# A change to a kernel

A Trainium2 kernel in Tile. Each change is traced through the code before it is run; then its result is given, and at the end why.

## The inputs

From the reference program:

~~~python
kernel_name = 'mk_xattn_ffn_d1_seqx_r2_6991c6'
~~~

The reference program's inputs, by name, type and shape:

~~~text
x: float32 [4, 1024, 512]
ctx_1024: float32 [4, 1024, 512]
L0_xattn_Wq: float32 [512, 512]
L0_xattn_bq: float32 [512]
L0_xattn_Wk: float32 [512, 512]
L0_xattn_bk: float32 [512]
L0_xattn_Wv: float32 [512, 512]
L0_xattn_bv: float32 [512]
L0_xattn_Wo: float32 [512, 512]
L0_xattn_bo: float32 [512]
L0_ffn_clip_x: float32 [1]
L0_ffn_clip_down: float32 [1]
L0_ffn_w_gate: float32 [1408, 512]
L0_ffn_w_up: float32 [1408, 512]
L0_ffn_w_down: float32 [512, 1408]
~~~

## The kernel

This version passes the check below. Parts that the changes do not touch are left out, as marked.

~~~python
# ... lines 1 to 4 stand in the diff
from concourse import bass_isa, mybir
from concourse.masks import make_identity
# ... lines 7 to 12 stand in the diff
PSUM = bass.MemoryType.PSUM
DRAM = bass.MemoryType.DRAM
P = 128
B, N, C = 4, 1024, 512
NH, D = 16, 32
FF = 1408
NCC = C // P
NIC = FF // P
QB = 256
NQB = N // QB
TEXT = NQB - 1
NT = B * N // P
TB = 512
NTB = B * N // TB
GROUPS = [(i, min(i + 4, NIC)) for i in range(0, NIC, 4)]
RESIDENT = 4
QK_SCALE = 1.0 / math.sqrt(D)
NEG = -1.0e30
EPS = 1e-5
QMAX = 127.0
MAGIC = 1.5 * 2.0**23
@with_exitstack
def kernel_body(ctx: ExitStack, tc: tile.TileContext, x, kv, Wq, bq, Wk, bk, Wv, bv, Wo, bo, clip_x, clip_down, w_gate, w_up, w_down, out):
    nc = tc.nc
    x_tok = x.rearrange("b n c -> (b n) c")
    kv_tok = kv.rearrange("b n c -> (b n) c")
    out_tok = out.rearrange("b n c -> (b n) c")
    cpool = ctx.enter_context(tc.tile_pool(name="cpool", bufs=1))
    small = ctx.enter_context(tc.tile_pool(name="small", bufs=3))
    dram = ctx.enter_context(tc.tile_pool(name="dram", bufs=1, space=DRAM))
    x1_d = dram.tile([B * N, C], F32, tag="x1_d", name="x1_d")
    h_d = [dram.tile([P, NIC, TB], F32, tag=f"h_d{i}", name=f"h_d{i}") for i in range(NTB - RESIDENT)]
    nc.scalar.preload_act_table_set("natural_log_exp_and_others")
    ident = cpool.tile([P, P], F32, tag="ident", name="ident")
    make_identity(nc, ident)
    identb = cpool.tile([P, P], BF16, tag="identb", name="identb")
    nc.vector.tensor_copy(identb, ident)
    ones = cpool.tile([P, P], F32, tag="ones", name="ones")
    nc.gpsimd.memset(ones, 1.0)
    magic_neg = cpool.tile([P, 1], F32, tag="magic_neg", name="magic_neg")
    nc.gpsimd.memset(magic_neg, -MAGIC)
    sig = {}
    for name, clip in (("x", clip_x), ("h", clip_down)):
        c = cpool.tile([P, 1], F32, tag=f"sig_{name}", name=f"sig_{name}")
        nc.scalar.dma_start(c, clip.partition_broadcast(P))
        nc.scalar.activation(c, c, AF.Exp, scale=-1.0)
        nc.vector.tensor_scalar_add(c, c, 1.0)
        nc.vector.reciprocal(c, c)
        sig[name] = c
    mv2 = cpool.tile([P, NT, 2], F32, tag="mv2", name="mv2")
    mx2 = cpool.tile([P, NT], F32, tag="mx2", name="mx2")
    mn2 = cpool.tile([P, NT], F32, tag="mn2", name="mn2")
    wgT = cpool.tile([P, NCC, FF], BF16, tag="wgT", name="wgT")
# ... lines 66 to 71 stand in the diff
        t = small.tile([P, n], F32, tag=f"rs_t{n}", name=f"t_{name}")
        r = small.tile([P, n], F32, tag=f"rs_r{n}", name=f"r_{name}")
        nc.vector.tensor_scalar_add(v, var, EPS)
        nc.scalar.activation(s, v, AF.Ln)
        nc.scalar.activation(s, s, AF.Exp, scale=-0.5)
        nc.vector.tensor_mul(t, s, s)
        nc.vector.tensor_mul(t, t, v)
        nc.vector.tensor_scalar(t, t, -0.5, 1.5, ALU.mult, ALU.add)
        nc.vector.tensor_mul(r, t, s)
        return r
    def quantise_rows(w, q, scale, n, name):
        rcp = small.tile([P, 1], F32, tag="q_rcp", name=f"rcp_{name}")
        nc.vector.tensor_reduce(scale, w, AX.X, ALU.max, apply_absolute_value=True)
        nc.vector.tensor_scalar_mul(scale, scale, 1.0 / QMAX)
        nc.vector.reciprocal(rcp, scale)
        nc.vector.tensor_scalar(w, w, rcp, -QMAX - 1.0, ALU.mult, ALU.max)
        nc.vector.tensor_scalar(w, w, QMAX, MAGIC, ALU.min, ALU.add)
        nc.vector.tensor_scalar_add(q, w, -MAGIC)
    def tensor_scale(amax_p, name):
        amax = small.tile([P, 1], F32, tag="ts_amax", name=f"amax_{name}")
        nc.gpsimd.partition_all_reduce(amax, amax_p, P, bass_isa.ReduceOp.max)
        scale = cpool.tile([P, 1], F32, tag=f"scale_{name}", name=f"scale_{name}")
        rcp = cpool.tile([P, 1], F32, tag=f"rcp_{name}", name=f"rcp_{name}")
        nc.vector.tensor_mul(scale, sig[name], amax)
        nc.vector.tensor_scalar_mul(scale, scale, 1.0 / QMAX)
        nc.vector.reciprocal(rcp, scale)
        return scale, rcp
    with ExitStack() as actx:
        ap = actx.enter_context(tc.tile_pool(name="ap", bufs=1))
        qp = actx.enter_context(tc.tile_pool(name="qp", bufs=4))
# ... lines 102 to 108 stand in the diff
        def load_block(src, c, tag, bufs=1):
            t = ld.tile([P, 2, C], F32, tag=tag, name=f"{tag}_{c}", bufs=bufs)
            nc.sync.dma_start(t, src[c * QB : (c + 1) * QB, :].rearrange("(t p) c -> p t c", p=P))
            return t
        W = {name: ap.tile([P, NCC, C], F32, tag=name, name=f"{name}_sb") for name in ("Wk", "Wv", "Wq", "Wo")}
        onesb = ap.tile([P, P], BF16, tag="onesb", name="onesb")
        nc.vector.memset(onesb, 1.0)
        idle = ps_mm.tile([P, 512], F32, tag="mm", name="idle")
        rhs = onesb.unsqueeze(1).to_broadcast([P, 4, P])
        for _ in range(24):
            nc.tensor.matmul(idle.rearrange("p (a b) -> p a b", a=4), onesb, rhs, start=True, stop=True)
        cb0 = load_block(kv_tok, 0, "cb")
        for name, w in (("Wk", Wk), ("Wv", Wv)):
            for ci in range(NCC):
                nc.sync.dma_start(W[name][:, ci, :], w[ci * P : (ci + 1) * P, :])
        xb0 = load_block(x_tok, 0, "xb")
        for name, w in (("Wq", Wq), ("Wo", Wo)):
            nc.sync.dma_start(W[name], w.rearrange("(c p) f -> p c f", p=P))
        brow = ap.tile([3 * NCC, P], F32, tag="brow", name="brow")
        for i, bias in enumerate((bq, bk, bv)):
            nc.scalar.dma_start(brow[i * NCC : (i + 1) * NCC, :], bias.rearrange("(c p) -> c p", p=P))
        bo_b = ap.tile([P, C], F32, tag="bo_b", name="bo_b")
        nc.scalar.dma_start(bo_b, bo.partition_broadcast(P))
        bqk = ap.tile([P, 3 * NCC], F32, tag="bqk", name="bqk")
        def columns_of_biases():
            pb = ps_mm.tile([P, 512], F32, tag="mm", name="pb")
            nc.tensor.matmul(pb[:, : 3 * NCC], brow, ident[: 3 * NCC, : 3 * NCC], start=True, stop=True)
            nc.vector.tensor_scalar_mul(bqk[:, :NCC], pb[:, :NCC], QK_SCALE)
            nc.vector.tensor_copy(bqk[:, NCC:], pb[:, NCC : 3 * NCC])
        def output_bias():
            bvr = wk2.tile([P, NCC, P], F32, tag="wst", name="bvr", bufs=1)
            nc.vector.tensor_copy(bvr, bqk[:, 2 * NCC :].unsqueeze(2).to_broadcast([P, NCC, P]))
            pb = ps_mm.tile([P, 512], F32, tag="mm", name="pbo")
            for cc in range(NCC):
                nc.tensor.matmul(pb, bvr[:, cc, :], W["Wo"][:, cc, :], start=(cc == 0), stop=(cc == NCC - 1))
            nc.vector.tensor_tensor(bo_b, pb, bo_b, ALU.add)
# ... lines 145 to 147 left out
        NMB = 4
# ... lines 149 to 151 left out
        Q, K, V = {}, {}, {}
        cbs, xbs = {0: cb0}, {0: xb0}
        def transposed(src, c, what):
            t = wk2.tile([P, NCC, QB], F32, tag="tT", name=f"{what}T_{c}", bufs=1)
            for i in range(2):
                pt = ps_mm.tile([P, NCC, P], F32, tag="mm", name=f"pt_{what}_{c}_{i}")
                for cc in range(NCC):
                    nc.tensor.transpose(pt[:, cc, :], src[:, i, cc * P : (cc + 1) * P], ident)
                nc.scalar.copy(t[:, :, i * P : (i + 1) * P], pt)
                yield t
        def project_rows(dst, w, b, rhs, scale, c):
            for co in range(0, NCC, 2):
                pk = ps_mm.tile([P, 2, QB], F32, tag="mm", name=f"pp_{c}_{co}")
                for a in range(2):
                    for ci in range(NCC):
                        lhs = W[w][:, ci, (co + a) * P : (co + a + 1) * P]
                        nc.tensor.matmul(pk[:, a, :], lhs, rhs[:, ci, :], start=(ci == 0), stop=(ci == NCC - 1))
                for a in range(2):
# ... lines 170 to 216 stand in the diff
        class Block:
            def __init__(self, b, qb):
                self.b, self.qb, self.c = b, qb, b * NQB + qb
                self.text = qb == TEXT
                self.keys = [b * NQB + k for k in range(NQB)] if self.text else [self.c]
                self.n = f"{b}_{qb}"
            def begin(self):
                self.oT = wk2.tile([P, NCC, QB], F32, tag="oT", name=f"oT_{self.n}", bufs=OUTS)
        class Unit:
            def __init__(self, block, g, part, parts):
                self.k, self.g, self.part, self.parts = block, g, part, parts
                self.n = f"{block.n}_{g}_{part}"
        state = {}
        def pair(name):
            return ps_sc.tile([P, 2, 2, QB], F32, tag="sc", name=name)
        def maxima(u):
            k, g = u.k, u.g
            q = Q[k.c]
            if u.part == 0:
                state[k.n, g] = small.tile([P, 2, 2, 2, 2], F32, tag="nmh", name=f"nmh_{u.n}", bufs=4)
            nmh = state[k.n, g]
            prs = [pair(f"s_{u.n}_{h}") for h in range(2)]
            if not k.text:
                for i in range(2):
                    for j in range(4):
                        nc.tensor.matmul(
                            prs[j // 2][:, j % 2, i, :], q[rows_of(j), g, i * P : (i + 1) * P], K[k.c][rows_of(j), g, :], start=True, stop=True
                        )
                for h in range(2):
                    nc.vector.tensor_reduce(nmh[:, h, :, :, 0], prs[h], AX.X, ALU.max, negate=True)
            else:
                i, half = u.part // 2, u.part % 2
                n = 2 * QB - (P if half and i == 0 else 0)
                for kk in range(2):
                    w = min(QB, n - kk * QB)
                    for j in range(4):
                        nc.tensor.matmul(
                            prs[j // 2][:, j % 2, kk, :w],
                            q[rows_of(j), g, i * P : (i + 1) * P],
                            K[k.keys[2 * half + kk]][rows_of(j), g, :w],
                            start=True,
                            stop=True,
                        )
                for h in range(2):
                    s = prs[h].rearrange("p j k q -> p j (k q)")
                    if half:
# ... lines 263 to 269 stand in the diff
                nm = small.tile([P, 4, 2], F32, tag="nm", name=f"nm_{u.n}")
                nc.vector.tensor_tensor(nm, nmh[:, :, :, 0], nmh[:, :, :, 1], ALU.min)
            else:
                nm = nmh[:, :, :, 0]
            nm = nm.rearrange("p j i -> p i j")
            nm2 = nm2s[turn[0] % NMB]
# ... lines 276 to 288 stand in the diff
            q = Q[k.c]
            prs = [pair(f"t_{u.n}_{h}") for h in range(2)]
            for j in range(4):
                rhs = nmT[j * D : j * D + 2, :].unsqueeze(1).to_broadcast([2, 2, QB])
                nc.tensor.matmul(prs[j // 2][:, j % 2, :, :], onesb[j * D : j * D + 2, :], rhs, start=True, stop=False)
            diag = k.text and u.part == TEXT
            for n in range(2):
                cols = slice(P, QB) if diag and n else slice(0, QB)
                for j in range(4):
                    nc.tensor.matmul(
                        prs[j // 2][:, j % 2, n, cols], kc[rows_of(j), g, n * P : (n + 1) * P], q[rows_of(j), g, cols], start=False, stop=(n == 1)
                    )
# ... lines 301 to 306 stand in the diff
                    nc.gpsimd.affine_select(out=d, in_=d, compare_op=ALU.is_ge, fill=0.0, base=0, pattern=[[0, 4], [1, P]], channel_multiplier=-1)
            u.pT = pT
            if u.part == 0:
                state["sum", k.n, g] = wk2.tile([P, 4, QB], F32, tag="sp", name=f"sp_{u.n}")
            sp = state["sum", k.n, g]
            for n in range(2):
                cols = slice(P, QB) if diag and n else slice(0, QB)
                if u.part == 0 and n == 0:
                    continue
                a = pT[:, :, 0, :] if u.part == 0 else sp[:, :, cols]
                nc.gpsimd.tensor_tensor(sp[:, :, cols], a, pT[:, :, n, cols], ALU.add)
        def values(u):
            k, g = u.k, u.g
            if u.part == 0:
                state["av"] = ps_av.tile([P, 2, QB], F32, tag="av", name=f"av_{u.n}")
            av = state["av"]
            diag = k.text and u.part == TEXT
            last = u.part == u.parts - 1
            va = V[k.keys[u.part]]
            for n in range(2):
                cols = slice(P, QB) if diag and n else slice(0, QB)
                for j in range(4):
                    nc.tensor.matmul(
                        av[rows_of(j), 0, cols],
                        va[:, n, g * P + j * D : g * P + (j + 1) * D],
                        u.pT[:, j, n, cols],
                        start=(u.part == 0 and n == 0),
                        stop=(last and n == 1),
                        tile_position=(0, j * D),
                        skip_group_check=True,
                    )
            if last:
                sp = state.pop(("sum", k.n, g))
                for j in range(4):
                    nc.tensor.matmul(
                        av[rows_of(j), 1, :], ones[:, :D], sp[:, j, :], start=False, stop=True, tile_position=(0, j * D), skip_group_check=True
                    )
# ... lines 344 to 493 stand in the diff
    hp = ctx.enter_context(tc.tile_pool(name="hp", bufs=RESIDENT))
    ps_g = ctx.enter_context(tc.tile_pool(name="ps_g", bufs=2, space=PSUM))
    ps_u = ctx.enter_context(tc.tile_pool(name="ps_u", bufs=2, space=PSUM))
    ps_t = ctx.enter_context(tc.tile_pool(name="ps_t", bufs=2, space=PSUM))
    ps_o = ctx.enter_context(tc.tile_pool(name="ps_o", bufs=2, space=PSUM))
    NTT = TB // P
    mean = fp.tile([P, NT], F32, tag="mean", name="mean")
    nc.vector.tensor_copy(mean, mv2[:, :, 0])
    rstd = rstd_of(mv2[:, :, 1], NT, "ln2")
    nc.vector.tensor_sub(mx2, mx2, mean)
    nc.vector.tensor_sub(mn2, mean, mn2)
    nc.vector.tensor_max(mx2, mx2, mn2)
    nc.vector.tensor_mul(mx2, mx2, rstd)
    amax_x = small.tile([P, 1], F32, tag="amax_p", name="amax_x")
    nc.vector.tensor_reduce(amax_x, mx2, AX.X, ALU.max)
# ... lines 509 to 513 left out
    def load_x1(tb, tag):
        t = f2.tile([P, NTT, C], F32, tag=tag, name=f"{tag}_{tb}")
        nc.sync.dma_start(t, x1_d[tb * TB : (tb + 1) * TB, :].rearrange("(t p) c -> p t c", p=P))
        return t
    def quantised_x(tb):
        xt = load_x1(tb, "xt")
        for t in range(NTT):
            n = tb * NTT + t
            nc.vector.tensor_scalar(xt[:, t, :], xt[:, t, :], mean[:, n : n + 1], ax[:, n : n + 1], ALU.subtract, ALU.mult)
        nc.vector.tensor_scalar(xt, xt, -QMAX - 1.0, QMAX, ALU.max, ALU.min)
        q = f2.tile([P, NTT, C], BF16, tag="xq", name=f"xq_{tb}")
        nc.vector.tensor_scalar(q, xt, MAGIC, -MAGIC, ALU.add, ALU.add)
        qT = f2.tile([P, NCC, TB], BF16, tag="xqT", name=f"xqT_{tb}")
        for cc in range(NCC):
            pt = ps_t.tile([P, TB], BF16, tag="tr", name=f"ptx_{tb}_{cc}")
            for t in range(NTT):
                nc.tensor.transpose(pt[:, t * P : (t + 1) * P], q[:, t, cc * P : (cc + 1) * P], identb)
            nc.scalar.copy(qT[:, cc, :], pt)
        return qT
    wdT = fp.tile([P, NIC, C], BF16, tag="wdT", name="wdT")
    sd = fp.tile([P, NCC], F32, tag="sd", name="sd")
    def down_unit(hc):
# ... lines 536 to 538 left out
        quantise_rows(w, q, sd[:, hc : hc + 1], FF, f"d_{hc}")
        for i0, i1 in GROUPS:
            n = i1 - i0
            pt = ps_t.tile([P, 4, P], BF16, tag="tr", name=f"ptd_{hc}_{i0}")
            for i in range(n):
                nc.tensor.transpose(pt[:, i, :], q[:, (i0 + i) * P : (i0 + i + 1) * P], identb)
            nc.scalar.copy(wdT[:, i0:i1, hc * P : (hc + 1) * P], pt[:, :n, :])
# ... lines 546 to 548 left out
    for tb in range(NTB):
        qT = nxt
        h = hp.tile([P, NIC, TB], F32, tag="h", name=f"h_{tb}")
        for ic in range(NIC):
            pg = ps_g.tile([P, TB], F32, tag="pg", name=f"pg_{tb}_{ic}")
            pu = ps_u.tile([P, TB], F32, tag="pu", name=f"pu_{tb}_{ic}")
            for ps, w in ((pg, wgT), (pu, wuT)):
                for cc in range(NCC):
                    nc.tensor.matmul(ps, w[:, cc, ic * P : (ic + 1) * P], qT[:, cc, :], start=(cc == 0), stop=(cc == NCC - 1))
            s = f3.tile([P, TB], F32, tag="silu", name=f"silu_{tb}_{ic}")
            nc.scalar.activation(s, pg, AF.Silu, scale=sg[:, ic : ic + 1])
            nc.vector.scalar_tensor_tensor(h[:, ic, :], pu, su[:, ic : ic + 1], s, ALU.mult, ALU.mult)
            for n, (i0, i1) in enumerate(GROUPS):
                if ic == i1 - 1:
                    col = tb * len(GROUPS) + n
                    nc.vector.tensor_reduce(hmax[:, col : col + 1], h[:, i0:i1, :], AX.XY, ALU.max, apply_absolute_value=True)
            if ic == NIC // 2 and tb + 1 < NTB:
# ... lines 566 to 572 left out
    amax_h = small.tile([P, 1], F32, tag="amax_p", name="amax_h")
    nc.vector.tensor_reduce(amax_h, hmax, AX.X, ALU.max)
    scale_h, rcp_h = tensor_scale(amax_h, "h")
    srow = fp.tile([P, C], F32, tag="srow", name="srow")
    psr = ps_o.tile([P, C], F32, tag="po", name="psr")
# ... lines 578 to 582 left out
    for tb in list(range(len(h_d), NTB)) + list(range(len(h_d))):
# ... lines 584 to 588 left out
        xr = load_x1(tb, "xt")
# ... lines 590 to 595 left out
        for t in range(NTT):
            po = ps_o.tile([P, C], F32, tag="po", name=f"pd_{tb}_{t}")
# ... lines 598 to 620 left out
def kernel(**inputs):
# ... lines 622 to 628 left out
    for name in _INS:
        a = _np.ascontiguousarray(inputs[name])
        arrays[f"in_{name}_dram"] = a
        args.append(nc.dram_tensor(f"in_{name}_dram", a.shape, _mybir.dt.from_np(a.dtype), kind="ExternalInput").ap())
    args.append(nc.dram_tensor("out_0_dram", (B, N, C), F32, kind="ExternalOutput").ap())
# ... lines 634 to 637 left out
~~~

## The check

Each version is built for the chip and then run in the instruction-level simulator with its race detector on. The run must end, and the outputs must be finite and agree with the reference within bounds. A version can fail by a data race, a semaphore race, a deadlock, NaN or inf, wrong values, a read of memory that it has not written, or a refusal by the build. The simulator fills memory that was never written with NaN and refuses most reads of bytes that still belong to an earlier tile. Tile gives a tile its slot at its first write; tiles of one tag take their slots in the order in which the code first writes them, while other ready work may be reordered; a deadlock over slots is found when the kernel is built.

## Change 1, to the kernel above

~~~diff
--- before.py
+++ after.py
@@ -1,4 +1,5 @@
 import math
+from collections import deque
 from contextlib import ExitStack
 import concourse.bass as bass
 import concourse.tile as tile
@@ -7,6 +8,7 @@
 from concourse._compat import with_exitstack
 F32 = mybir.dt.float32
 BF16 = mybir.dt.bfloat16
+I8 = mybir.dt.int8
 AF = mybir.ActivationFunctionType
 ALU = mybir.AluOpType
 AX = mybir.AxisListType
@@ -66,6 +68,8 @@
     wuT = cpool.tile([P, NCC, FF], BF16, tag="wuT", name="wuT")
     sg = cpool.tile([P, NIC], F32, tag="sg", name="sg")
     su = cpool.tile([P, NIC], F32, tag="su", name="su")
+    eps = cpool.tile([P, 1], F32, tag="eps", name="eps")
+    nc.gpsimd.memset(eps, EPS)
     def rstd_of(var, n, name):
         v = small.tile([P, n], F32, tag=f"rs_v{n}", name=f"v_{name}")
         s = small.tile([P, n], F32, tag=f"rs_s{n}", name=f"s_{name}")
@@ -102,7 +106,7 @@
         kp = actx.enter_context(tc.tile_pool(name="kp", bufs=7))
         ld = actx.enter_context(tc.tile_pool(name="ld", bufs=1))
         wk2 = actx.enter_context(tc.tile_pool(name="wk2", bufs=2))
-        nmp = actx.enter_context(tc.tile_pool(name="nmp", bufs=4))
+        nmp = actx.enter_context(tc.tile_pool(name="nmp", bufs=5))
         ps_sc = actx.enter_context(tc.tile_pool(name="ps_sc", bufs=3, space=PSUM))
         ps_av = actx.enter_context(tc.tile_pool(name="ps_av", bufs=1, space=PSUM))
         ps_mm = actx.enter_context(tc.tile_pool(name="ps_mm", bufs=1, space=PSUM))
@@ -170,47 +174,95 @@
                     bias = bqk[:, b + co + a : b + co + a + 1]
                     nc.scalar.activation(dst[:, co + a, :], pk[:, a, :], AF.Identity, bias=bias, scale=scale)
                 yield
-        def project_kv(c):
-            for cT in transposed(cbs.pop(c), c, "c"):
-                yield
-            if c == 0:
-                columns_of_biases()
-            if c + 1 < B * NQB:
-                cbs[c + 1] = load_block(kv_tok, c + 1, "cb")
-            K[c] = kp.tile([P, NCC, QB], F32, tag="kT", name=f"kT_{c}")
-            yield from project_rows(K[c], "Wk", NCC, cT, 1.0, c)
-            V[c] = kp.tile([P, 2, C], F32, tag="va", name=f"va_{c}")
-            for i in range(2):
-                pv = ps_mm.tile([P, 512], F32, tag="mm", name=f"pv_{c}_{i}")
-                for ci in range(NCC):
-                    nc.tensor.matmul(pv, cT[:, ci, i * P : (i + 1) * P], W["Wv"][:, ci, :], start=(ci == 0), stop=(ci == NCC - 1))
-                nc.scalar.copy(V[c][:, i, :], pv)
-                yield
-        def project_q(c, then):
-            xb = xbs.pop(c)
+        class Job:
+            def __init__(self, kind, c, then):
+                self.kind, self.c, self.then = kind, c, then
+                self.small, self.big = 0, 0
+                self.bigs = 4 if kind == "kv" else 2
+            def run_small(self):
+                src = cbs[self.c] if self.kind == "kv" else xbs[self.c]
+                if self.small == 0:
+                    if self.kind == "q":
+                        while not ready.get(self.c):
+                            background.popleft()()
+                    self.T = wk2.tile([P, NCC, QB], F32, tag="tT", name=f"{self.kind}T_{self.c}")
+                i = self.small
+                pt = ps_mm.tile([P, NCC, P], F32, tag="mm", name=f"pt_{self.kind}_{self.c}_{i}")
+                for cc in range(NCC):
+                    nc.tensor.transpose(pt[:, cc, :], src[:, i, cc * P : (cc + 1) * P], ident)
+                nc.scalar.copy(self.T[:, :, i * P : (i + 1) * P], pt)
+                self.small += 1
+                if self.kind == "kv" and self.c == 0 and self.small == 2:
+                    columns_of_biases()
+                if self.small == 2 and self.then is not None:
+                    if self.kind == "kv":
+                        cbs[self.then] = load_block(kv_tok, self.then, "cb")
+                    else:
+                        xbs[self.then] = load_block(x_tok, self.then, "xb")
+                        normalise(self.then)
+            def rows(self, dst, w, b, scale, co):
+                pk = ps_mm.tile([P, 2, QB], F32, tag="mm", name=f"pp_{self.kind}_{self.c}_{co}")
+                for a in range(2):
+                    for ci in range(NCC):
+                        lhs = W[w][:, ci, (co + a) * P : (co + a + 1) * P]
+                        nc.tensor.matmul(pk[:, a, :], lhs, self.T[:, ci, :], start=(ci == 0), stop=(ci == NCC - 1))
+                for a in range(2):
+                    bias = bqk[:, b + co + a : b + co + a + 1]
+                    nc.scalar.activation(dst[:, co + a, :], pk[:, a, :], AF.Identity, bias=bias, scale=scale)
+            def run_big(self):
+                c, i = self.c, self.big
+                if self.kind == "q":
+                    if i == 0:
+                        Q[c] = qp.tile([P, NCC, QB], F32, tag="qT", name=f"qT_{c}")
+                    self.rows(Q[c], "Wq", 0, QK_SCALE, 2 * i)
+                elif i < 2:
+                    if i == 0:
+                        K[c] = kp.tile([P, NCC, QB], F32, tag="kT", name=f"kT_{c}")
+                    self.rows(K[c], "Wk", NCC, 1.0, 2 * i)
+                else:
+                    i -= 2
+                    if i == 0:
+                        V[c] = kp.tile([P, 2, C], F32, tag="va", name=f"va_{c}")
+                    pv = ps_mm.tile([P, 512], F32, tag="mm", name=f"pv_{c}_{i}")
+                    for ci in range(NCC):
+                        nc.tensor.matmul(pv, self.T[:, ci, i * P : (i + 1) * P], W["Wv"][:, ci, :], start=(ci == 0), stop=(ci == NCC - 1))
+                    nc.scalar.copy(V[c][:, i, :], pv)
+                self.big += 1
+        background = deque()
+        ready = {}
+        def normalise(c):
             st = small.tile([P, 2, 6], F32, tag="st", name=f"st_{c}")
             mv = small.tile([P, 2, 2], F32, tag="mv", name=f"mv_{c}")
-            for i in range(2):
-                nc.vector.bn_stats(st[:, i, :], xb[:, i, :])
-                nc.vector.bn_aggr(mv[:, i, :], st[:, i, :])
-            r = rstd_of(mv[:, :, 1], 2, f"ln1_{c}")
-            for i in range(2):
-                nc.vector.tensor_scalar(xb[:, i, :], xb[:, i, :], mv[:, i, 0:1], r[:, i : i + 1], ALU.subtract, ALU.mult)
-            for yT in transposed(xb, c, "y"):
-                yield
-            if then is not None:
-                xbs[then] = load_block(x_tok, then, "xb")
-            Q[c] = qp.tile([P, NCC, QB], F32, tag="qT", name=f"qT_{c}")
-            yield from project_rows(Q[c], "Wq", 0, yT, QK_SCALE, c)
+            s = small.tile([P, 2], F32, tag="ln_s", name=f"ln_s_{c}")
+            t = small.tile([P, 2], F32, tag="ln_t", name=f"ln_t_{c}")
+            xb = xbs[c]
+            def statistics():
+                for i in range(2):
+                    nc.vector.bn_stats(st[:, i, :], xb[:, i, :])
+                    nc.vector.bn_aggr(mv[:, i, :], st[:, i, :])
+            def deviation():
+                nc.scalar.activation(s, mv[:, :, 1], AF.Ln, bias=eps)
+                nc.scalar.activation(s, s, AF.Exp, scale=-0.5)
+                v = mv[:, :, 1]
+                nc.gpsimd.tensor_scalar_add(v, v, EPS)
+                nc.gpsimd.tensor_tensor(t, s, s, ALU.mult)
+                nc.gpsimd.tensor_tensor(t, t, v, ALU.mult)
+                nc.gpsimd.tensor_scalar(t, t, -0.5, 1.5, ALU.mult, ALU.add)
+                nc.gpsimd.tensor_tensor(s, s, t, ALU.mult)
+            def apply():
+                for i in range(2):
+                    nc.vector.tensor_scalar(xb[:, i, :], xb[:, i, :], mv[:, i, 0:1], s[:, i : i + 1], ALU.subtract, ALU.mult)
+                ready[c] = True
+            background.extend((statistics, deviation, apply))
+        normalise(0)
         NC_ = B * NQB
         Q_ORDER = list(range(NC_ - 3)) + [NC_ - 1, NC_ - 3, NC_ - 2]
-        KV_STEPS, Q_STEPS = [1, 1, 4, 4, 4, 4], [1, 1, 4, 4]
+        SMALL, BIG = 1, 4
         def all_projections():
             order = []
             for c in range(NC_ - 3):
                 order += [("kv", c), ("q", c)]
-            order += [("kv", NC_ - 3), ("kv", NC_ - 2), ("q", NC_ - 1), ("kv", NC_ - 1), ("q", NC_ - 3), ("q", NC_ - 2)]
-            return order
+            return order + [("kv", NC_ - 3), ("kv", NC_ - 2), ("q", NC_ - 1), ("kv", NC_ - 1), ("q", NC_ - 3), ("q", NC_ - 2)]
         def rows_of(j):
             return slice(j * D, (j + 1) * D)
         OUTS = 3
@@ -263,7 +315,7 @@
                         nc.vector.tensor_tensor(s[:, :, n - P : n], s[:, :, n - P : n], mask.unsqueeze(1).to_broadcast([P, 2, P]), ALU.add)
                     nc.vector.tensor_reduce(nmh[:, h, :, i, half], s[:, :, :n], AX.X, ALU.max, negate=True)
         turn = [0]
-        def shifts(u):
+        def minus_maxima(u):
             k, g = u.k, u.g
             nmh = state.pop((k.n, g)).rearrange("p h j i s -> p (h j) i s")
             if k.text:
@@ -276,13 +328,16 @@
             turn[0] += 1
             nc.vector.tensor_copy(nm2[:, :, :, 0], nm)
             nc.vector.tensor_tensor(nm2[:, :, :, 1], nm, nm2[:, :, :, 0], ALU.subtract)
+            u.nm2 = nm2
+        def shifts(u):
+            k, g, nm2 = u.k, u.g, u.nm2
             pt = ps_mm.tile([P, QB], BF16, tag="mm", name=f"pn_{u.n}")
             for i in range(2):
                 nc.tensor.transpose(pt[:, i * P : (i + 1) * P], nm2[:, i, :, :].rearrange("p j d -> p (j d)"), identb)
             nmT = nmp.tile([P, QB], BF16, tag="nmT", name=f"nmT_{u.n}")
             nc.scalar.copy(nmT, pt)
             state["T", k.n, g] = nmT
-        def weights(u):
+        def weights(u, between):
             k, g = u.k, u.g
             nmT = state["T", k.n, g]
             kc = K[k.keys[u.part]]
@@ -301,6 +356,8 @@
             pT = wk2.tile([P, 4, 2, QB], F32, tag="pT", name=f"pT_{u.n}")
             for h in range(2):
                 nc.scalar.activation(pT[:, 2 * h : 2 * h + 2], prs[h], AF.Exp)
+                if h == 0:
+                    between()
             if diag:
                 for n in range(2):
                     d = pT[:, :, n, n * P : (n + 1) * P]
@@ -344,150 +401,236 @@
                 if g == 0:
                     k.begin()
                 avs = small.tile([P, 2, QB], F32, tag="avs", name=f"avs_{u.n}", bufs=2)
-                nc.scalar.copy(avs, av)
-                nc.vector.reciprocal(avs[:, 1, :], avs[:, 1, :])
-                nc.vector.tensor_tensor(k.oT[:, g, :], avs[:, 0, :], avs[:, 1, :], ALU.mult)
+                oT = k.oT
+                def quotient():
+                    nc.vector.reciprocal(avs[:, 1, :], avs[:, 1, :])
+                    nc.gpsimd.tensor_tensor(oT[:, g, :], avs[:, 0, :], avs[:, 1, :], ALU.mult)
+                return avs, av, quotient
+        later = []
         class Output:
             def __init__(self, k):
-                self.k, self.xr, self.i, self.po = k, None, 0, None
+                self.k, self.xr, self.i, self.po, self.biased = k, None, 0, None, False
             def load(self):
                 if self.xr is None:
                     self.xr = load_block(x_tok, self.k.c, "xr", bufs=2)
+                    later.append(self.add_bias)
+            def add_bias(self):
+                if not self.biased:
+                    self.biased = True
                     nc.gpsimd.tensor_tensor(self.xr, self.xr, bo_b.unsqueeze(1).to_broadcast([P, 2, C]), ALU.add)
             def products(self, po, i, ccs):
                 for cc in ccs:
                     nc.tensor.matmul(po, self.k.oT[:, cc, i * P : (i + 1) * P], W["Wo"][:, cc, :], start=(cc == 0), stop=(cc == NCC - 1))
             def take(self, po, i):
+                self.add_bias()
                 xr, t0 = self.xr, 2 * self.k.c
                 nc.vector.tensor_tensor(xr[:, i, :], po, xr[:, i, :], ALU.add)
-                st = small.tile([P, 6], F32, tag="st2", name=f"st2_{self.k.n}_{i}")
-                nc.vector.bn_stats(st, xr[:, i, :])
-                nc.vector.bn_aggr(mv2[:, t0 + i, :], st)
+                name = f"st2_{self.k.n}_{i}"
+                def statistics():
+                    st = small.tile([P, 6], F32, tag="st2", name=name)
+                    nc.vector.bn_stats(st, xr[:, i, :])
+                    nc.vector.bn_aggr(mv2[:, t0 + i, :], st)
+                    nc.vector.tensor_reduce(mx2[:, t0 + i : t0 + i + 1], xr[:, i, :], AX.X, ALU.max)
+                    nc.vector.tensor_reduce(mn2[:, t0 + i : t0 + i + 1], xr[:, i, :], AX.X, ALU.min)
                 if i == 1:
-                    nc.vector.tensor_reduce(mx2[:, t0 : t0 + 2], xr, AX.X, ALU.max)
-                    nc.vector.tensor_reduce(mn2[:, t0 : t0 + 2], xr, AX.X, ALU.min)
                     nc.gpsimd.dma_start(x1_d[t0 * P : (t0 + 2) * P, :].rearrange("(t p) c -> p t c", p=P), xr)
+                return statistics
             def step(self):
                 po = ps_mm.tile([P, 512], F32, tag="mm", name=f"po_{self.k.n}_{self.i}")
                 self.products(po, self.i, range(NCC))
-                self.take(po, self.i)
+                background.appendleft(self.take(po, self.i))
                 self.i += 1
+        quantised = [False]
         def weight_unit(n):
             src, dst, scales, what = (w_gate, wgT, sg, "g") if n % 2 == 0 else (w_up, wuT, su, "u")
             ic = n // 2
+            scale = scales[:, ic : ic + 1]
             w = wk2.tile([P, C], F32, tag="wst", name=f"w_{what}_{ic}", bufs=1)
+            w8 = wk2.tile([P, C], I8, tag="w8", name=f"w8_{what}_{ic}", bufs=1)
+            q = wk2.tile([P, C], BF16, tag="wqt", name=f"wq_{what}_{ic}", bufs=1)
+            rcp = small.tile([P, 1], F32, tag="q_rcp", name=f"rcp_{what}_{ic}")
+            quantised[0] = False
             nc.sync.dma_start(w, src[ic * P : (ic + 1) * P, :])
-            q = wk2.tile([P, C], BF16, tag="wqt", name=f"wq_{what}_{ic}")
-            quantise_rows(w, q, scales[:, ic : ic + 1], C, f"{what}_{ic}")
-            pw = ps_mm.tile([P, NCC, P], BF16, tag="mm", name=f"pw_{what}_{ic}")
-            for cc in range(NCC):
-                nc.tensor.transpose(pw[:, cc, :], q[:, cc * P : (cc + 1) * P], identb)
-            nc.vector.tensor_copy(dst[:, :, ic * P : (ic + 1) * P], pw)
+            def largest():
+                nc.vector.tensor_reduce(scale, w, AX.X, ALU.max, apply_absolute_value=True)
+                nc.vector.tensor_scalar_mul(scale, scale, 1.0 / QMAX)
+                nc.vector.reciprocal(rcp, scale)
+            def quantise():
+                nc.scalar.activation(w8, w, AF.Identity, scale=rcp)
+                nc.gpsimd.tensor_copy(q, w8)
+                quantised[0] = True
+            def transpose():
+                pw = ps_mm.tile([P, NCC, P], BF16, tag="mm", name=f"pw_{what}_{ic}")
+                for cc in range(NCC):
+                    nc.tensor.transpose(pw[:, cc, :], q[:, cc * P : (cc + 1) * P], identb)
+                nc.scalar.copy(dst[:, :, ic * P : (ic + 1) * P], pw)
+            return largest, quantise, transpose
         units = []
         for b in range(B):
             for qb in range(NQB) if b < B - 1 else (0, TEXT, 1, 2):
                 k = Block(b, qb)
                 parts = NQB if k.text else 1
                 units += [Unit(k, g, part, parts) for g in range(NCC) for part in range(parts)]
-        T_LAG, V_LAG = 4, 6
+        T_LAG, V_LAG = 5, 6
         n_img, n_text = NCC * TEXT, NCC * NQB
         last_of = {c: max(n for n, u in enumerate(units) if c in u.k.keys) for c in range(NC_)}
-        order = all_projections()
-        then = dict(zip(Q_ORDER, Q_ORDER[1:] + [None]))
-        pending, done, spent = [], set(), 0
-        for kind, c in order:
-            gen = project_kv(c) if kind == "kv" else project_q(c, then[c])
-            costs = KV_STEPS if kind == "kv" else Q_STEPS
-            pending += [(kind, c, i, cost, gen) for i, cost in enumerate(costs)]
-        TOTAL = sum(p[3] for p in pending)
+        then_q = dict(zip(Q_ORDER, Q_ORDER[1:] + [None]))
+        jobs = [Job(kind, c, then_q[c] if kind == "q" else (c + 1 if c + 1 < NC_ else None)) for kind, c in all_projections()]
+        done, spent = set(), 0
+        at_small, at_big = 0, 0
         KV_BUFS = 7
-        def may_project(n):
-            kind, c, i, _, _ = pending[0]
-            if kind == "q" or c < KV_BUFS or i < 2:
+        def can_small():
+            return at_small < len(jobs) and at_small <= at_big + 1
+        def small_step():
+            nonlocal at_small, spent
+            jobs[at_small].run_small()
+            spent += SMALL
+            if jobs[at_small].small == 2:
+                at_small += 1
+        def can_big(n):
+            if at_big == len(jobs) or at_small <= at_big:
+                return False
+            j = jobs[at_big]
+            if j.kind == "q" or j.c < KV_BUFS:
                 return True
-            return last_of[c - KV_BUFS] + (T_LAG if i < 4 else V_LAG) < n
-        def project():
-            nonlocal spent
-            kind, c, i, cost, gen = pending.pop(0)
-            next(gen)
-            spent += cost
-            if i == len(KV_STEPS if kind == "kv" else Q_STEPS) - 1:
-                done.add((kind, c))
+            return last_of[j.c - KV_BUFS] + (T_LAG if j.big < 2 else V_LAG) < n
+        def big_step():
+            nonlocal at_big, spent
+            j = jobs[at_big]
+            j.run_big()
+            spent += BIG
+            if j.big == j.bigs:
+                done.add((j.kind, j.c))
+                at_big += 1
         def need(kind, c, n):
             while (kind, c) not in done:
-                assert may_project(n)
-                project()
+                if at_small <= at_big:
+                    small_step()
+                else:
+                    assert can_big(n)
+                    big_step()
         def target(n):
-            first = sum(KV_STEPS + Q_STEPS)
+            first, n = 6 * BIG + 4 * SMALL, n + 1.5
             if n < n_img:
                 return first + (NQB - 1) * first * n / n_img
-            t = NQB * first * (1 + (n - n_img) / (n_img + n_text))
-            late = 2 * sum(Q_STEPS)
-            n1 = len(units) - n_text - 2 * NCC
-            return min(t, TOTAL - late + max(0, n - n1) * late / n_text)
-        outputs, shifts_due = [], []
-        weights_left = list(range(2 * NIC))
+            return NQB * first * (1 + (n - n_img) / (n_img + n_text))
+        outputs = []
         def step_output():
             outputs[0].step()
             if outputs[0].i == 2:
                 outputs.pop(0)
                 for o in outputs[:2]:
                     o.load()
-        def other(n):
-            if outputs:
+        def finished(k):
+            outputs.append(Output(k))
+            for o in outputs[:2]:
+                o.load()
+        def large(n):
+            if n < LATE:
+                if outputs and (len(outputs) > 1 or spent + BIG >= target(n)):
+                    step_output()
+                elif can_big(n) and spent < target(n):
+                    big_step()
+                elif outputs:
+                    step_output()
+                elif can_big(n) and spent < target(n) + 3 * BIG:
+                    big_step()
+                else:
+                    return False
+            elif n % 2 == 0 and n < len(units):
+                return False
+            elif can_big(n):
+                big_step()
+            elif outputs:
                 step_output()
-            elif weights_left and n % 4 == 0:
-                weight_unit(weights_left.pop(0))
             else:
                 return False
             return True
-        actx.enter_context(tc.manual_schedule(engines={mybir.EngineType.PE}))
+        LATE = len(units) - n_text - NCC
+        E = mybir.EngineType
+        actx.enter_context(tc.manual_schedule(engines={E.PE, E.DVE, E.Activation, E.Pool}))
         tail = Output(units[-1].k)
+        weight_stages, n_weights = deque(), 0
+        last_small = None
         for n in range(len(units) + V_LAG):
+            previous = units[n - 1] if 0 < n <= len(units) else None
             if n < len(units):
                 u = units[n]
                 need("kv", u.k.keys[u.part], n)
                 need("q", u.k.c, n)
                 maxima(u)
                 if u.part == u.parts - 1:
-                    shifts_due.append((n, u))
-            if shifts_due and shifts_due[0][0] < n:
-                shifts(shifts_due.pop(0)[1])
+                    minus_maxima(u)
+            if n == 1:
+                output_bias()
+            full = large(n)
+            fs = list(later)
+            later.clear()
+            for f in fs:
+                f()
+            if background:
+                f = background.popleft()
+                f()
+                if background and f.__name__ in ("deviation", "quantise"):
+                    background.popleft()()
+            def shifts_of_previous():
+                if previous is not None and previous.part == previous.parts - 1:
+                    shifts(previous)
+            def weights_now():
+                if T_LAG <= n < len(units) + T_LAG:
+                    weights(units[n - T_LAG], shifts_of_previous)
+                else:
+                    shifts_of_previous()
+            def values_now():
+                if n < V_LAG:
+                    return None
+                u = units[n - V_LAG]
+                if u.part == u.parts - 1 and u.g == 0:
+                    while len(outputs) >= OUTS:
+                        step_output()
+                if u is units[-1]:
+                    tail.load()
+                    while outputs:
+                        step_output()
+                    for f in background:
+                        f()
+                    background.clear()
+                    po = pair("po_tail").rearrange("p a b c -> p a (b c)")
+                    for i in range(2):
+                        tail.products(po[:, i, :], i, range(NCC - 1))
+                    tail.po = po
+                return values(u)
+            if full:
+                weights_now()
+                ends = values_now()
             else:
-                other(n)
+                ends = values_now()
+                weights_now()
+            if weight_stages and quantised[0]:
+                weight_stages.popleft()()
+            elif can_small():
+                small_step()
+            if n > n_img and n_weights < 2 * NIC and not weight_stages and len(background) < 2:
+                stages = weight_unit(n_weights)
+                background.extend(stages[:2])
+                weight_stages.append(stages[2])
+                n_weights += 1
+            if n < LATE and spent + BIG < target(n) and can_big(n + 1):
+                big_step()
+            if ends is not None:
+                avs, av, quotient = ends
+                nc.scalar.copy(avs, av)
+                later.append(quotient)
             if n >= V_LAG:
                 u = units[n - V_LAG]
-                if u.part == u.parts - 1:
-                    if u.g == 0:
-                        while len(outputs) >= OUTS:
-                            step_output()
-                    if u is units[-1]:
-                        tail.load()
-                        while outputs:
-                            step_output()
-                        po = pair("po_tail").rearrange("p a b c -> p a (b c)")
-                        for i in range(2):
-                            tail.products(po[:, i, :], i, range(NCC - 1))
-                values(u)
                 if u.part == u.parts - 1 and u.g == NCC - 1 and u is not units[-1]:
-                    outputs.append(Output(u.k))
-                    for o in outputs[:2]:
-                        o.load()
-            if pending and spent + 4 < target(n) and may_project(n):
-                project()
-            if n == 1:
-                output_bias()
-            if T_LAG <= n < len(units) + T_LAG:
-                weights(units[n - T_LAG])
-            if pending and spent < target(n) and may_project(n + 1):
-                project()
-            elif n >= T_LAG:
-                other(n)
+                    later.append(lambda k=u.k: finished(k))
+        for f in later:
+            f()
         for i in range(2):
-            tail.products(po[:, i, :], i, [NCC - 1])
-            tail.take(po[:, i, :], i)
-        while weights_left:
-            weight_unit(weights_left.pop(0))
+            tail.products(tail.po[:, i, :], i, [NCC - 1])
+            tail.take(tail.po[:, i, :], i)()
+        assert n_weights == 2 * NIC and not weight_stages and not background
     fp = ctx.enter_context(tc.tile_pool(name="fp", bufs=1))
     f2 = ctx.enter_context(tc.tile_pool(name="f2", bufs=2))
     f3 = ctx.enter_context(tc.tile_pool(name="f3", bufs=3))
~~~

### Trace

1. The diff in order.
 - Adds imports, `I8`, and `eps` ([P,1], memset on Pool).
 - `nmp` goes from 4 to 5 slots.
 - The generators become `Job`: tag `tT` now takes two slots, and `mm`, `kT`, `va`, `qT` are written in small and big steps.
 - `normalise` is split into three closures, with tags `st`, `mv`, `ln_s`, `ln_t`.
 - `shifts` is split into `minus_maxima` and `shifts`. `weights` calls `between()` between its two Exps.
 - `values` returns a deferred `quotient` (tags `avs`, `oT`).
 - `Output` defers its bias add and statistics (tag `xr`, two slots).
 - `weight_unit` goes through int8 `w8` and one-slot `wqt`.
 - `T_LAG` is 5. The main loop is rewritten, with manual order on PE, DVE, Activation and Pool.

2. Space, in bytes per partition.
 - `cpool` about 24704; `small` about 6848; `ap` 32768+256+512+2048+64 plus mask and `nm2s`, taken as 2560 (their lines are left out), gives 38208.
 - `qp` 16384; `kp` 7*8192=57344; `ld` 16384.
 - `wk2` = 8192+12288+2048+16384+8192+1024+512 = 48640; `nmp` 2560.
 - The sum is 211072. The Trainium skill's SBUF page gives about 208 KiB usable, 212992. About 1.9 KiB remain.
 - PSUM: three two-bank `sc` slots, `av`, `mm`: 8 banks.

3. Does `run_small` read anything unwritten? For job q0, `while not ready.get(self.c)` runs `statistics`, `deviation`, `apply` before the transposes. Later x blocks are loaded and queued at `self.small == 2`, in `Q_ORDER` (0..12, 15, 13, 14), which is the q job order. Biases come at kv0's second small step, before any big step. Covered.

4. `tT` slots: `at_small <= at_big + 1` lets one job run ahead. When job m first writes T, all bigs of m-2 are already emitted. Two slots are enough.

5. `kT`/`va`, 7 slots: can a write come before the old readers are emitted? `last_of[c-7] + T_LAG < n` (V_LAG for V) puts those reads in an earlier step. The trailing `can_big(n + 1)` follows both `weights_now` and `values_now`. Can the assert in `need` fire? Batches start at units 0, 28, 56, 84.
 - kv7 is needed by 40 (q7 at 40), with last_of[0]=24.
 - kv11 is needed at 71 at the latest (q11 at 68), with last_of[4]=52 and 58<68.
 - kv15 is needed at 91, with last_of[8]=80 and 86<91.
 It holds at all of them.

6. `qT`, 4 slots, has no guard: `if j.kind == "q" ... return True`. Does pacing keep it behind the old reads? `large` allows `spent < target(n)+12`.
 - Q7 reuses Q3 (text units 12..27, last weights at 32). At least 216 is spent before it, so 112+4(n+1.5-12) > 204 and n is at least 34.
 - Q11 reuses Q7 (last weights 60). Spent 328 gives n of at least 62.
 - Q4 reuses Q0 (last weights 8) and starts at n=13 at the earliest.
 - Q14, the sixteenth, reuses Q11 (last weights 88). Spent 440 gives n above 90.
 - The forced calls, q7 at 40 and q11 at 68, are later still.
 No write waits on a later read.

7. `nmT`: at step n the weights matmuls of unit n-5 are emitted before `between()` writes the one for n-1. Live are n-5 to n-1, five slots. For text, part 0 starts at idx; shifts are emitted at idx+4 and part 0's weights at idx+5. The value exists in time.

8. `between()` sits in Activation's order as Exp h0, copy nmT, Exp h1. The copy waits on PE transposes, which follow both score pairs. The second pair needs a `sc` slot freed by a DVE maximum already emitted. No cycle. `pT`: with weights first, n-5 and n-6 are live, two slots; `sp` likewise.

9. `av` has one bank. `nc.scalar.copy(avs, av)` is at the end of the step, and the next `values` is in the next step. The quotient runs from `later` before that step's values. The Pool multiply uses `oT` and `avs` only, both SBUF, so the ban on PSUM is respected. `oT`: `finished` is queued after the last quotient, and `while len(outputs) >= OUTS` leaves at most two older blocks plus the current one.

10. `xr`: can a load wait on `statistics` that DVE meets only after a use of the new block? When A's second half pops it, a third block's load would wait for A's statistics, sitting at the head of `background`. `fs` may emit `add_bias` on Pool first, but the DVE work before the statistics is only a reciprocal fed by Activation, so DVE reaches them. A cycle would need three outputs drained in one run. With two queued before `LATE`, one step is taken per trip, and blocks end at least 4 trips apart.

11. The late part, `LATE`=92. Block 11 is finished at 90, block 12 at 94. At most a few bigs remain, on odd trips, and both outputs go by about 107. Block 15 is queued at 110 and emitted at 111 and 112; block 13 is queued at 114 and emitted at 115 and 116. At n=117 the queue is empty when `tail.load()` runs. `background` is emptied there, quotient g2 ran earlier in that trip, and g3 runs in `for f in later`, before the last products.

12. `weight_unit`: a new unit starts only when `weight_stages` is empty, so w, w8 and q have been read. Each takes about two trips plus interruptions; 22 fit in the trips 13..117, so the final assert holds.

13. Values: `nc.scalar.activation(w8, w, AF.Identity, scale=rcp)` replaces magic rounding by an int8 conversion. Magnitudes reach 127 within fp32 rounding, so nearest rounding stays in range. The Trainium skill does not say how the conversion rounds; truncation would shift weights by up to one level. int8 to bf16 is exact up to 127. LayerNorm keeps its Newton step: `v` gets EPS after Ln has read the variance, and column 0 is untouched.

14. Weighing: the closest places are the `qT` pacing, which clears by two trips (34 against 32), the `xr` load ahead of deferred statistics, closed by `background.popleft()` in the same trip, and about 1.9 KiB of spare space. Int8 rounding is the open risk for values. No printed line leads to a failure, so a pass is forecast. The riskiest new access is the reused `xr` slot, closed by `background.appendleft(self.take(po, self.i))`, which puts the statistics next on DVE.

Verdict before the run: it passes the check (chance of passing: 75 in 100).

### Result

The version passed the check. It also gave the right result on a Trainium2 chip.

## Why change 1 passed

A near version read memory that it had not written, or went out of bounds:

~~~text
RuntimeError: Attempt to read data for sbuf tensor oT_3_1_7902 (id: 710) accessed memory that's potentially conflicting with
  - oT_2_3_5957 (line 276, id: 570)
~~~

From that version to this one:

~~~diff
--- before.py
+++ after.py
@@ -522,4 +522,8 @@
                 for o in outputs[:2]:
                     o.load()
+        def finished(k):
+            outputs.append(Output(k))
+            for o in outputs[:2]:
+                o.load()
         def large(n):
             if n < LATE:
@@ -561,7 +565,8 @@
                 output_bias()
             full = large(n)
-            for f in later:
+            fs = list(later)
+            later.clear()
+            for f in fs:
                 f()
-            later.clear()
             if background:
                 f = background.popleft()
@@ -620,7 +625,5 @@
                 u = units[n - V_LAG]
                 if u.part == u.parts - 1 and u.g == NCC - 1 and u is not units[-1]:
-                    outputs.append(Output(u.k))
-                    for o in outputs[:2]:
-                        o.load()
+                    later.append(lambda k=u.k: finished(k))
         for f in later:
             f()
~~~

The place most likely to break is the last column of an `oT` tile. `values(u)` only returns `quotient`. Its `nc.gpsimd.tensor_tensor(oT[:, g, :], ...)` is traced a trip later, from `fs`, after `full = large(n)`, which may run `step_output()` and read all four columns.

The near version ran `outputs.append(Output(u.k))` in the trip of the last values. For block `3_1` (units 104..107) that trip is 113. At n=114 the test `n % 2 == 0 and n < len(units)` no longer holds back an output, since `len(units)` is 112. `large` therefore emitted the products before the g=3 quotient. Column 3 of `oT_3_1` was unwritten. With three slots, the tile three blocks earlier is `oT_2_3`, the one the message names. Blocks `3_0` and `3_3` end at 93 and 109, and their next trips are even and below 112, so `large` returned False.

Now `later.append(lambda k=u.k: finished(k))` follows `later.append(quotient)`, so the block joins `outputs` only after its quotient is traced. `3_1` is queued at 114 and read from 115. Copying and clearing `later` first moves a newly queued `add_bias` to the next trip and is not what orders the quotient.

The deciding rule, from the message and the check: bytes must be written under the new tile before they are read.

The trace in hindsight. The forecast was right. Step 9 decided it with "`finished` is queued after the last quotient", and step 11 carried it to trips 114, 115 and 116. Neither tested what an earlier append would do when `large` precedes `fs`, and step 14 ranked `xr` as riskier.

Step 6 is false at "gives n above 90": 440 < 124 + 4(n-10.5) already holds at n=90, where the right side is 442. That is still after the last weights at 88.

Step 5 gives wrong values for `last_of`. The test `c in u.k.keys` looks at the whole block's keys, so every unit of a text block counts: `last_of[0]`, `last_of[4]` and `last_of[8]` are 27, 55 and 83, not 24, 52 and 80. The assert in `need` still holds, with 33 < 40, 61 < 68 and 89 < 91.

Step 12's "about two trips plus interruptions" was an estimate; the build settles that the final assert holds. Step 2 rested on left-out `mask` and `nm2s` lines; the build settles that the space fits. The check and the correct chip result settle the int8 rounding doubt of step 13 for these inputs.

To carry over. When a tile's last write is deferred into a queue of closures, check that its consumer is released only after that closure runs, including in the closing trips where a parity or bound test stops holding the consumer back.
